# A change to a kernel

A Trainium2 kernel in Tile. Each change is traced through the code before it is run; then its result is given, and at the end why.

## The inputs

From the reference program:

~~~python
kernel_name = 'mk_sandwich_d2_jaxref_r8_c09c84'
~~~

The reference program's inputs, by name, type and shape:

~~~text
L0_attn_x: float32 [16, 512, 128]
L0_attn_w_qkv: float32 [3072, 128]
L0_attn_w_out: float32 [128, 1024]
L0_ffn_centroids: float32 [8, 128]
L0_ffn_ln_g: float32 [128]
L0_ffn_ln_b: float32 [128]
L0_ffn_w1: float32 [8, 128, 512]
L0_ffn_b1: float32 [8, 512]
L0_ffn_w2: float32 [8, 512, 128]
L0_ffn_b2: float32 [8, 128]
L1_attn_Wqkv: float32 [128, 384]
L1_attn_bqkv: float32 [384]
L1_attn_Wout: float32 [128, 128]
L1_attn_bout: float32 [128]
L1_ffn_W1: float32 [128, 512]
L1_ffn_b1: float32 [512]
L1_ffn_quantum_phases: float32 [512]
L1_ffn_quantum_weights_real: float32 [512]
L1_ffn_quantum_weights_imag: float32 [512]
L1_ffn_W2: float32 [512, 128]
L1_ffn_b2: float32 [128]
~~~

## The kernel

This version passes the check below. Parts that the changes do not touch are left out, as marked.

~~~python
import math
from contextlib import ExitStack
import numpy as np
import concourse.bass as bass
import concourse.tile as tile
from concourse import mybir
from concourse._compat import with_exitstack
from concourse.masks import make_identity
F32 = mybir.dt.float32
I32 = mybir.dt.int32
F32R = mybir.dt.float32r
BF16 = mybir.dt.bfloat16
AF = mybir.ActivationFunctionType
ALU = mybir.AluOpType
AX = mybir.AxisListType
PSUM = bass.MemoryType.PSUM
AFTER = mybir.DependencyInfo(mybir.DependencyClass.Sync, mybir.DependencyReason.DATA)
DRAM = bass.MemoryType.DRAM
P = 128
B, T, C = 16, 512, 128
NTB = T // P
NT = B * NTB
LN_EPS = 1e-5
RMS_EPS = 1e-6
H0, D0, WIN = 16, 64, 32
QT = 64
KW = QT + WIN
NEG = -1e30
# ... lines 29 to 37 stand in the diff
TWO_PI = 2.0 * math.pi
INV_2PI = 1.0 / TWO_PI
ROUND = 12582912.0
PI_A = 6.28125
PI_B = TWO_PI - PI_A
PI_IN = 3.1415925
TURN = 6.283185
def constants():
    t = np.arange(T, dtype=np.float32)
    def angles(d):
        inv = (1.0 / np.float32(10000.0) ** (np.arange(0, d, 2, dtype=np.float32) / np.float32(d))).astype(np.float32)
        return np.outer(t, inv).astype(np.float32).T
    a = angles(D0)
    rope0 = np.tile(np.stack([np.cos(a), np.sin(a)], 1), (4, 1, 1))
    a = angles(D1)
    rope1 = np.stack([np.cos(a), np.sin(a)], 1)
    rope1 = np.tile(np.repeat(rope1, H1 // 4, 0), (8, 1, 1))
    q, k = np.arange(QT)[:, None], np.arange(KW)[None, :]
    inside = (k >= q) & (k <= q + WIN)
    mask = np.stack([inside & (k + QT * i >= WIN) for i in range(T // QT)], 1)
    mask = np.where(mask, 0.0, NEG).reshape(QT, NTB, 2, KW).transpose(0, 2, 1, 3)
# ... lines 59 to 72 stand in the diff
        self.tc, self.nc, self.a = tc, tc.nc, a
        self.keep = ctx.enter_context(tc.tile_pool(name="keep", bufs=1))
        self.small = ctx.enter_context(tc.tile_pool(name="small", bufs=3))
    def const(self, shape, name, dtype=F32):
        return self.keep.tile(shape, dtype, name=name, tag=name)
def per_token(ap, n=P):
    return ap.unsqueeze(2).to_broadcast([ap.shape[0], ap.shape[1], n])
def stats(net, x4, name):
    nc, k = net.nc, x4.shape[1]
    st = net.small.tile([P, k, 6], F32, name=f"st_{name}", tag="st")
# ... lines 83 to 87 left out
def coeffs(net, mv, mul, add, name, r=None, nm=None):
    nc, k = net.nc, mv.shape[1]
    v = net.small.tile([P, k], F32, name=f"v_{name}", tag="cv")
    if r is None:
        r = net.small.tile([P, k], F32, name=f"r_{name}", tag="cr")
        nm = net.small.tile([P, k], F32, name=f"nm_{name}", tag="cnm")
    nc.vector.tensor_scalar(v, mv[:, :, 1], mul, add, op0=ALU.mult, op1=ALU.add)
    nc.gpsimd.tensor_tensor(r, v, net.mhalf[:, 0:1].to_broadcast([P, k]), ALU.pow)
    nc.vector.scalar_tensor_tensor(nm, mv[:, :, 0], -1.0, r, op0=ALU.mult, op1=ALU.mult)
    return r, nm
def scaled(net, out4, x4, r, nm):
    for j in range(x4.shape[1]):
        net.nc.vector.tensor_scalar(
            out4[:, j, :], x4[:, j, :], r[:, j : j + 1], nm[:, j : j + 1], op0=ALU.mult, op1=ALU.add
        )
def normed(net, pool, x4, name, mul=1.0, add=LN_EPS):
    r, nm = coeffs(net, stats(net, x4, name), mul, add, name)
    z = pool.tile([P, x4.shape[1], C], F32, name=f"z_{name}", tag="z")
# ... lines 106 to 110 left out
def normed_in(net, x4, name, out, scale=None, mul=1.0, add=LN_EPS):
# ... lines 112 to 120 left out
    nc.vector.tensor_scalar(v, mv[:, :, 1], mul, add, op0=ALU.mult, op1=ALU.add)
    r = net.small.tile([P, k], F32, name=f"r_{name}", tag="cr")
    nc.gpsimd.tensor_tensor(r, v, net.mhalf[:, 0:1].to_broadcast([P, k]), ALU.pow)
    yield 2
    nm = net.small.tile([P, k], F32, name=f"nm_{name}", tag="cnm")
    nc.vector.scalar_tensor_tensor(nm, mv[:, :, 0], -1.0, r, op0=ALU.mult, op1=ALU.mult)
    for j in range(k):
        if scale:
            scale(out[:, j, :], x4[:, j, :], r[:, j : j + 1], nm[:, j : j + 1])
        else:
            nc.gpsimd.tensor_scalar(
                out[:, j, :], x4[:, j, :], r[:, j : j + 1], nm[:, j : j + 1], op0=ALU.mult, op1=ALU.add
            )
def run_due(tasks, now):
    for task in list(tasks):
        if task[0] <= now:
            lag = next(task[1], None)
            if lag is None:
                tasks.remove(task)
            else:
                task[0] = now + lag
def transposed(net, psum, z4, name, tag):
    ps = psum.tile([P, T], F32, name=f"tp_{name}", tag=tag)
    for j in range(z4.shape[1]):
        net.nc.tensor.transpose(ps[:, j * P : (j + 1) * P], z4[:, j, :], net.ident)
    return ps
def setup(net):
    nc, a = net.nc, net.a
    net.x = []
    for b in range(B):
        xb = net.const([P, NTB, C], f"x{b}")
        net.x.append(xb)
    net.load_x = lambda b: nc.sync.dma_start(out=net.x[b], in_=a["L0_attn_x"][b].rearrange("(j p) d -> p j d", p=P))
    net.load_x(0)
    net.ident = net.const([P, P], "ident")
    make_identity(nc, net.ident)
    net.mhalf = net.const([P, 1], "mhalf")
    nc.gpsimd.memset(net.mhalf, -0.5)
    net.ones = net.const([P, P], "ones")
    nc.gpsimd.memset(net.ones, 1.0)
    net.zr = net.const([P, B, NTB], "zr")
# ... lines 162 to 168 stand in the diff
    at = 0
    net.col_at = {}
    for key, n in (
        ("L0_ffn_b1", E * FC), ("L1_ffn_b1", FC), ("L1_ffn_quantum_phases", FC),
        ("L1_ffn_quantum_weights_real", FC), ("L1_ffn_quantum_weights_imag", FC),
        ("L0_ffn_ln_g", 1), ("L0_ffn_ln_b", 1), ("L0_ffn_centroids", E),
    ):
        src = a[key]
        if key == "L0_ffn_b1":
# ... lines 178 to 180 left out
        nc.scalar.dma_start(out=rows[at : at + n, :], in_=src)
        net.col_at[key] = (at, n)
        at += n
    net.cols = net.const([P, P], "pcol")
    with net.tc.tile_pool(name="ps_setup", bufs=1, space=PSUM) as ps:
        pt = ps.tile([P, P], F32, name="pt_cols")
        nc.tensor.transpose(pt, rows, net.ident)
        nc.vector.tensor_copy(net.cols, pt)
    def col(key):
        i, n = net.col_at[key]
        return net.cols[:, i : i + n]
    net.col = col
def windowed_attention(net):
    nc, tc, a = net.nc, net.tc, net.a
    NU, NP, NC = 2 * B, H0 // 4, H0 * D0 // P
    HALF = D0 // 2
    with ExitStack() as ctx:
        wp = ctx.enter_context(tc.tile_pool(name="w0", bufs=1))
        rope = wp.tile([P, 2, T], F32, name="rope0")
        nc.scalar.dma_start(out=rope, in_=a["c_rope0"])
        mask = wp.tile([P, 2, NTB, KW], BF16, name="mask0")
        eye = wp.tile([P, P], BF16, name="eye0")
        nc.vector.tensor_copy(eye, net.ident)
        wqk = wp.tile([P, 2, NG, 2, P], F32, name="wqk")
        wv = wp.tile([P, H0 * D0], F32, name="wv")
        wo = wp.tile([P, NC, C], F32, name="wo0")
        with tc.tile_pool(name="wload", bufs=1) as lp, tc.tile_pool(name="ps_w", bufs=2, space=PSUM) as ps:
# ... lines 208 to 210 left out
            raw = lp.tile([P, 2 * NG, 2, C], F32, name="raw_qk")
# ... lines 212 to 220 left out
            for g in range(NG):
                pt = ps.tile([P, 2, 2, P], F32, name=f"pw_{g}", tag="pw")
# ... lines 223 to 226 left out
            for g in range(NC // 4):
                pt = ps.tile([P, 4, P], F32, name=f"pwv_{g}", tag="pw")
# ... lines 229 to 231 left out
            for g in range(NC // 4):
                pt = ps.tile([P, 4, P], F32, name=f"pwo_{g}", tag="pw")
# ... lines 234 to 245 left out
        tok = ctx.enter_context(tc.tile_pool(name="tok0", bufs=2))
        rp = ctx.enter_context(tc.tile_pool(name="turn0", bufs=2))
        up = ctx.enter_context(tc.tile_pool(name="unit0", bufs=2))
        sp = ctx.enter_context(tc.tile_pool(name="s0", bufs=3))
        dp = ctx.enter_context(tc.tile_pool(name="far0", bufs=3, space=DRAM))
        ps_s = ctx.enter_context(tc.tile_pool(name="ps0_s", bufs=1, space=PSUM))
        ps_q = ctx.enter_context(tc.tile_pool(name="ps0_q", bufs=1, space=PSUM))
        ps_x = ctx.enter_context(tc.tile_pool(name="ps0_x", bufs=3, space=PSUM))
        ps_o = ctx.enter_context(tc.tile_pool(name="ps0_o", bufs=1, space=PSUM))
        xnT, ao, oT, pairs, tasks = {}, {}, {}, {}, []
        def by_scalar(out, x, r, nm):
            nc.scalar.activation(out, x, AF.Identity, bias=nm, scale=r)
        def prepare(b):
# ... lines 259 to 261 left out
            pz = transposed(net, ps_x, z, f"a{b}", "x")
# ... lines 263 to 266 left out
        def project(u, kind, g):
            b, half = divmod(u, 2)
            n = f"{u}_{kind}_{g}"
            ps = ps_q.tile([P, 2, T], F32, name=f"pq_{n}", tag="q")
# ... lines 271 to 278 left out
            far = dp.tile([2, 2, 2, HALF, T], F32, name=f"far_{n}", tag="far")
# ... lines 280 to 283 left out
            at = kind * WIN
# ... lines 285 to 288 left out
        def values(u, j):
            b, half = divmod(u, 2)
            pv = ps_x.tile([P, T], F32, name=f"pv_{u}_{j}", tag="x")
            nc.tensor.matmul(
                pv, lhsT=xnT[b][:, WIN + j * P : WIN + (j + 1) * P], rhs=wv[:, half * T : (half + 1) * T],
                start=True, stop=True,
            )
            nc.scalar.copy(v_odd[u % 2][:, j, :], pv)
            if j == NTB - 1:
                odd, even = v_odd[u % 2], v_even[u % 2]
                nc.sync.dma_start(out=even[:64, 1:, :], in_=odd[64:, : NTB - 1, :])
                nc.sync.dma_start(out=even[64 : 64 + WIN, :, :], in_=odd[:WIN, :, :])
                nc.sync.dma_start(out=even[WIN:64, 0, :], in_=odd[P - WIN :, NTB - 1, :])
        def score(n):
# ... lines 303 to 305 left out
            for c in range(2):
                for r in range(2):
                    at = slice(64 * r, 64 * r + 64)
# ... lines 309 to 312 left out
            for j in range(NTB):
                for c in range(2):
                    t = j * P + c * 64
                    for r in range(2):
                        at = slice(64 * r, 64 * r + 64)
# ... lines 318 to 339 left out
        def turn(n):
            pr = pairs[n]
            prT = sp.tile([P, 2, 2, NTB, QT], F32, name=f"prT_{n}", tag="prT")
            pt = [ps_x.tile([P, 2, NTB, QT], F32, name=f"pt_{n}_{c}", tag="x") for c in range(2)]
            for r in range(2):
                for j in range(NTB):
                    for c in range(2):
                        at = slice(QT * c, QT * c + QT)
# ... lines 348 to 351 left out
        def products(n):
# ... lines 353 to 356 left out
            po = ps_o.tile([P, T], F32, name=f"po_{n}", tag="o")
            for j in range(NTB):
                for c in range(2):
                    v = (v_even, v_odd)[c][u % 2]
                    t = j * P + c * 64
                    for r in range(2):
                        at = (2 * p + r) * D0
                        nc.tensor.matmul(
                            po[D0 * r : D0 * r + D0, t : t + 64], lhsT=v[:KW, j, at : at + D0],
                            rhs=prT[:KW, c, r, j, :], start=True, stop=True,
                        )
            nc.vector.tensor_copy(oT[u][:, p, :], po)
        def project_out(u, part):
            b, half = divmod(u, 2)
            pf = ps_x.tile([P, 2, C], F32, name=f"pf_{u}_{part}", tag="x")
            o = oT[u]
            for i in range(2):
                j = 2 * part + i
# ... lines 375 to 379 left out
            if half == 0 and part == 0:
                ao[b] = tok.tile([P, NTB, C], F32, name=f"ao_{b}", tag="ao")
            to = ao[b][:, 2 * part : 2 * part + 2, :]
            if half == 0:
                nc.scalar.copy(to, pf)
            else:
                nc.vector.tensor_tensor(to, to, pf, ALU.add)
        def close(b):
            xb, o = net.x[b], ao.pop(b)
            yield 1
            yield from normed_in(net, o, f"ao{b}", o)
            nc.gpsimd.tensor_tensor(xb, xb, o, ALU.add)
            yield 1
            mv = stats(net, xb, f"e{b}")
            yield 1
            coeffs(net, mv, 1.0, LN_EPS, f"y{b}", net.yr[:, b, :], net.ynm[:, b, :])
            coeffs(net, mv, 1.0 + LN_EPS, LN_EPS * LN_EPS, f"ez{b}", net.zr[:, b, :], net.znm[:, b, :])
            yield 1
# ... lines 398 to 403 stand in the diff
            nc.scalar.activation(
# ... lines 405 to 418 stand in the diff
            for n in range(-NP - 2, NP * (NU + 2) + 16):
                u, p = divmod(n, NP)
                if 0 <= n - 1 < NP * NU:
                    weigh(n - 1)
                if 0 <= n < NP * NU:
                    score(n)
                ahead, k = divmod(n + NP + 2, NP)
                if ahead < NU:
                    kind, g = ((1, 0), (0, 0), (1, 1), (0, 1))[k]
                    task = project(ahead, kind, g)
                    tasks.append([n + next(task), task])
                if 0 <= u + 1 < NU and p >= 2:
                    values(u + 1, p - 1)
                if p == 0 and 0 <= u - 2 < NU:
                    project_out(u - 2, 1)
                    if u % 2:
                        tasks.append([n, close((u - 2) // 2)])
                if 0 <= n - 2 < NP * NU:
                    products(n - 2)
                if 0 <= n - 1 < NP * NU:
                    turn(n - 1)
                if 0 <= u + 1 < NU and p % 2:
                    values(u + 1, p // 2 * 3)
                if p == 2 and 0 <= u - 1 < NU:
                    project_out(u - 1, 0)
                if p == 0 and u % 2 and (u + 3) // 2 < B:
# ... lines 445 to 605 stand in the diff
    KR = 6 * D1
    with ExitStack() as ctx:
        wp = ctx.enter_context(tc.tile_pool(name="w1", bufs=1))
        raw = wp.tile([P, 3, H1, D1], F32, name="raw1")
        nc.sync.dma_start(out=raw, in_=a["L1_attn_Wqkv"].rearrange("c (s h d) -> c s h d", s=3, h=H1))
        rope = wp.tile([P, 2, T], F32, name="rope1")
        nc.scalar.dma_start(out=rope, in_=a["c_rope1"])
        w = wp.tile([P, 2, 2, 2, 2, HD, HQ], F32, name="wqk1")
        for half in range(2):
            for kind in range(2):
                of = raw[:, kind, :, half * HD : half * HD + HD].rearrange("c (z s r) d -> c r z d s", z=2, r=2)
                for r in range(2):
                    for z in range(2):
                        nc.vector.tensor_copy(w[:, half, kind, r, z], of[:, r, z])
        bias = wp.tile([P, 2], F32, name="bias1")
        bq = a["L1_attn_bqkv"].rearrange("(k z s r d o) -> k r z d s o", k=3, z=2, s=HQ, r=2, o=1)
        for half in range(2):
            for kind in range(2):
                for r in range(2):
                    for z in range(2):
                        at = ((kind * 2 + r) * 2 + z) * HD * HQ
                        nc.scalar.dma_start(
                            out=bias[at : at + HD * HQ, half : half + 1],
                            in_=bq[kind, r, z, half * HD : half * HD + HD],
                        )
        vbias = wp.tile([P, 1, H1 * D1], F32, name="vbias")
        nc.sync.dma_start(
            out=vbias[:, 0, :], in_=a["L1_attn_bqkv"].rearrange("(o n) -> o n", o=1)[:, 2 * C :].to_broadcast([P, C])
        )
        wo = wp.tile([P, C], F32, name="wo1")
        nc.sync.dma_start(out=wo, in_=a["L1_attn_Wout"])
        bout = wp.tile([P, 1, C], F32, name="bout")
        nc.sync.dma_start(
            out=bout[:, 0, :], in_=a["L1_attn_bout"].rearrange("(o c) -> o c", o=1).to_broadcast([P, C])
        )
        ones_row = net.ones[: H1, :]
        qs = [wp.tile([P, HQ, T], F32R, name=f"qs{i}") for i in range(5)]
        ks = [wp.tile([P, HQ, T], F32R, name=f"ks{i}") for i in range(5)]
# ... lines 644 to 656 left out
        dp = ctx.enter_context(tc.tile_pool(name="far1", bufs=2, space=DRAM))
        tok = ctx.enter_context(tc.tile_pool(name="tok1", bufs=2))
        rp = ctx.enter_context(tc.tile_pool(name="rope1p", bufs=1))
        op = ctx.enter_context(tc.tile_pool(name="out1", bufs=1))
        up = ctx.enter_context(tc.tile_pool(name="unit1", bufs=2))
        ep = ctx.enter_context(tc.tile_pool(name="e1", bufs=12))
        ps_s = ctx.enter_context(tc.tile_pool(name="ps1_s", bufs=2, space=PSUM))
        ps_e = ctx.enter_context(tc.tile_pool(name="ps1_e", bufs=3, space=PSUM))
        ps_o = ctx.enter_context(tc.tile_pool(name="ps1_o", bufs=1, space=PSUM))
# ... lines 666 to 669 left out
        def arrive(b):
            xb = net.x[b]
            hb = tok.tile([P, NTB, C], F32, name=f"hb_{b}", tag="fo")
            for j in range(NTB):
                n = b * NTB + j
                nc.gpsimd.indirect_dma_start(
                    out=hb[:, j, :], out_offset=None, in_=net.back,
                    in_offset=bass.IndirectOffsetOnAxis(ap=net.slots[:, n : n + 1], axis=0),
# ... lines 678 to 689 left out
        def project(b):
# ... lines 691 to 693 left out
            pz = two_banks(f"tp_f{b}")[:, 0, :]
# ... lines 695 to 700 left out
            ps = two_banks(f"pqk_{b}")
# ... lines 702 to 800 left out
                e = ep.tile([P, T], F32, name=f"ex_{b}_{k}_{r}", tag="ex")
# ... lines 802 to 821 left out
            sc = op.tile([P, T * H1 // P], F32, name=f"sc_{b}", tag="sc")
# ... lines 823 to 829 left out
            far = dp.tile([H1, 1, T], F32, name=f"far_{b}", tag="far")
# ... lines 831 to 844 left out
        heaps, nms, outs, weights, tasks = {}, {}, [], [], []
# ... lines 846 to 869 left out
def sine_ffn(net, out):
    nc, tc, a = net.nc, net.tc, net.a
    with ExitStack() as ctx:
        wp = ctx.enter_context(tc.tile_pool(name="w2", bufs=1))
        w1 = wp.tile([P, FF], F32, name="w1f")
        nc.sync.dma_start(out=w1, in_=a["L1_ffn_W1"])
        w2 = wp.tile([P, FC, C], F32, name="w2f")
        nc.sync.dma_start(out=w2, in_=a["L1_ffn_W2"].rearrange("(f p) d -> p f d", p=P))
        b2 = wp.tile([P, C], F32, name="b2f")
        nc.sync.dma_start(out=b2, in_=a["L1_ffn_b2"].rearrange("(o c) -> o c", o=1).to_broadcast([P, C]))
        b1, theta = net.col("L1_ffn_b1"), net.col("L1_ffn_quantum_phases")
        wr, wi = net.col("L1_ffn_quantum_weights_real"), net.col("L1_ffn_quantum_weights_imag")
        def column(name):
            return wp.tile([P, FC], F32, name=name)
# ... lines 884 to 905 left out
        nc.vector.scalar_tensor_tensor(base, b1, 0.1, r, op0=ALU.mult, op1=ALU.add)
        nc.vector.tensor_scalar(base, base, INV_2PI, None, op0=ALU.mult)
        tok = ctx.enter_context(tc.tile_pool(name="tok2", bufs=3))
        hp = ctx.enter_context(tc.tile_pool(name="hidden2", bufs=2))
        up = ctx.enter_context(tc.tile_pool(name="unit2", bufs=5))
        ps_t = ctx.enter_context(tc.tile_pool(name="ps2_t", bufs=1, space=PSUM))
        ps_h = ctx.enter_context(tc.tile_pool(name="ps2_h", bufs=5, space=PSUM))
        ps_o = ctx.enter_context(tc.tile_pool(name="ps2_o", bufs=2, space=PSUM))
# ... lines 914 to 916 left out
        def enter(b):
# ... lines 918 to 920 left out
            pz = transposed(net, ps_t, z, f"g{b}", "t")
            zTs[b] = tok.tile([P, T], F32, name=f"zT2_{b}", tag="zT")
            nc.scalar.copy(zTs[b], pz)
        def hidden(b, f):
            u = f"{b}_{f}"
            if f == 0:
                hTs[b] = hp.tile([P, FC, T], F32, name=f"hT2_{b}", tag="hT")
            ph = ps_h.tile([P, T], F32, name=f"ph2_{u}", tag="h")
            nc.tensor.matmul(ph, lhsT=w1[:, f * P : (f + 1) * P], rhs=zTs[b], start=True, stop=True)
            turns = up.tile([P, T], F32, name=f"turns_{u}", tag="turns")
            nc.scalar.activation(turns, ph, AF.Identity, bias=base[:, f : f + 1], scale=0.1 * INV_2PI)
            yield 1
            whole = up.tile([P, T], F32, name=f"whole_{u}", tag="whole")
            nc.vector.tensor_scalar(whole, turns, ROUND, -ROUND, op0=ALU.add, op1=ALU.add)
            nc.gpsimd.tensor_tensor(turns, turns, whole, ALU.subtract)
            yield 1
            nc.scalar.activation(turns, turns, AF.Sin, scale=TURN)
            yield 1
            nc.vector.scalar_tensor_tensor(whole, turns, amp[:, f : f + 1], ph, op0=ALU.mult, op1=ALU.add)
            yield 1
            nc.scalar.activation(hTs[b][:, f, :], whole, AF.Relu, bias=b1[:, f : f + 1])
        def leave(b):
            xb, hT = net.x[b], hTs[b]
            po = ps_o.tile([P, NTB, C], F32, name=f"po2_{b}", tag="o")
            for j in range(NTB):
                for f in range(FC):
                    nc.tensor.matmul(
                        po[:, j, :], lhsT=hT[:, f, j * P : (j + 1) * P], rhs=w2[:, f, :],
                        start=(f == 0), stop=(f == FC - 1),
                    )
                yield 1
            o = tok.tile([P, NTB, C], F32, name=f"go_{b}", tag="go")
            nc.vector.tensor_tensor(o, po, b2.unsqueeze(1).to_broadcast([P, NTB, C]), ALU.add)
# ... lines 954 to 957 left out
        tasks = []
        with tc.manual_schedule():
            for now in range(-6, FC * B + 20):
                b, f = divmod(now, FC)
                if 0 <= b < B:
                    tasks.append([now, hidden(b, f)])
                for at, what in ((6, enter), (-FC - 4, leave)):
                    b, f = divmod(now + at, FC)
                    if f == 0 and 0 <= b < B:
                        tasks.append([now, what(b)])
                run_due(tasks, now)
            assert not tasks
@with_exitstack
# ... lines 971 to 978 stand in the diff
    for _ in attention:
        pass
    sine_ffn(net, out)
def kernel(**inputs):
    import concourse.bacc as bacc
    from concourse.bass_utils import run_bass_kernel_spmd as run
    nc = bacc.Bacc("TRN2", target_bir_lowering=False, num_devices=1)
    arrays, a = {}, {}
    for name, x in {**inputs, **constants()}.items():
        x = np.ascontiguousarray(x)
        arrays[f"in_{name}_dram"] = x
        a[name] = nc.dram_tensor(f"in_{name}_dram", x.shape, mybir.dt.from_np(x.dtype), kind="ExternalInput").ap()
    out = nc.dram_tensor("out_dram", (B, T, C), F32, kind="ExternalOutput").ap()
# ... lines 992 to 995 left out
~~~

## The check

Each version is built for the chip and then run in the instruction-level simulator with its race detector on. The run must end, and the outputs must be finite and agree with the reference within bounds. A version can fail by a data race, a semaphore race, a deadlock, NaN or inf, wrong values, a read of memory that it has not written, or a refusal by the build. The simulator fills memory that was never written with NaN and refuses most reads of bytes that still belong to an earlier tile. Tile gives a tile its slot at its first write; tiles of one tag take their slots in the order in which the code first writes them, while other ready work may be reordered; a deadlock over slots is found when the kernel is built. The race detector takes semaphore waits and drains, with what follows from them, as order. Queue order serves between TensorE's matmuls and transposes, except in the row-tile case below; on another engine it does not order a compute instruction's write after an earlier compute instruction's read, whatever the distance. It also counts as data races, when nothing orders them, two engines on one PSUM bank and 32-partition quadrant, reads included; two matmuls from different row tiles of one tiling mode into one bank and quadrant; and two Pool instructions in which different Q7 cores both read or both write the same 16 partitions, the cores being counted from each operand's start partition. A wait on an engine's compute instruction covers its earlier compute instructions. Most reads of SBUF or PSUM bytes last written under another tensor's name are refused, padding included.

## Change 1, to the kernel above

~~~diff
--- before.py
+++ after.py
@@ -29,9 +29,11 @@
 E, FF = 8, 512
 CAP = B * T // E
 FC = FF // P
-SHIFTS = list(range(27, -1, -3))
-NC0 = 3
-NCR = 7
+SHIFTS = list(range(29, 1, -3)) + [0]
+NR = len(SHIFTS)
+NCAND = 8
+HR = 32
+FAR = 3.4028234663852886e38
 H1, D1 = 16, 8
 NG, NJ, PADH = 4, 4, 32
 SCALE1 = D1 ** -0.5
@@ -59,14 +61,24 @@
     mask = np.concatenate([mask, mask])
     i = np.arange(P)
     tri = i[:, None] < i[None, :]
-    cand = [0xBFFFFFFF, 0x00000000, 0x40000000]
-    for s in SHIFTS:
-        cand += [j << s for j in range(1, NCR + 1)]
-    cand = np.tile(np.array(cand, np.uint32).view(np.int32), (P, 1))
+    c, g = i // B, i % B
+    u = (c.astype(np.uint32) << SHIFTS[0]).astype(np.uint32)
+    first = np.where(u >> 31, u ^ np.uint32(1 << 31), ~u)
+    steps = [first] + [np.where(c < 4, c, 0) << x if x == 0 else c << x for x in SHIFTS[1:]]
+    steps = np.stack(steps, 1).astype(np.uint32).view(np.int32)
+    cc = np.arange(NCAND)
+    weight = np.stack([np.where((cc > 0) & ((cc < 4) | (x > 0)), 2.0 ** x, 0.0) for x in SHIFTS])
+    weight = np.tile(weight.reshape(1, -1), (P, 1))
+    pick = c[:, None] == cc[None, :]
+    same = c[:, None] == c[None, :]
+    lower = same & (g[:, None] < g[None, :])
+    hr = np.tile(np.arange(HR)[None, :], (P, 1))
+    slot = i[:, None] + P * cc[None, :]
+    route = np.concatenate([weight, pick, same, lower, tri, hr, hr + 1, slot, i[:, None]], 1)
     f = np.float32
     return {
         "c_rope0": rope0.astype(f), "c_rope1": rope1.astype(f), "c_mask": mask.astype(f),
-        "c_tri": tri.astype(f), "c_cand": cand,
+        "c_steps": steps, "c_route": route.astype(f),
     }
 class Net:
     def __init__(self, ctx, tc, a):
@@ -162,7 +174,6 @@
     net.znm = net.const([P, B, NTB], "znm")
     net.yr = net.const([P, B, NTB], "yr")
     net.ynm = net.const([P, B, NTB], "ynm")
-    net.scores = net.const([P, E, NT], "scores")
     net.slots = net.const([P, NT], "slots", I32)
     rows = net.const([P, P], "prow")
     nc.gpsimd.memset(rows, 0.0)
@@ -398,6 +409,7 @@
             z = tok.tile([P, NTB, C], F32, name=f"z_e{b}", tag="z")
             for j in range(NTB):
                 by_scalar(z[:, j, :], xb[:, j, :], net.zr[:, b, j : j + 1], net.znm[:, b, j : j + 1])
+            nc.sync.dma_start(out=net.seen[b * T : b * T + T, :].rearrange("(j p) d -> p j d", p=P), in_=z)
             yield 2
             pz = transposed(net, ps_x, z, f"e{b}", "x")
             nT = tok.tile([P, T], F32, name=f"nT_{b}", tag="nT")
@@ -405,14 +417,11 @@
                 nT, pz, AF.Identity, bias=net.col("L0_ffn_ln_b"), scale=net.col("L0_ffn_ln_g")
             )
             yield 1
-            pe = ps_x.tile([P, NTB, E], F32, name=f"pe_{b}", tag="x")
-            for j in range(NTB):
-                nc.tensor.matmul(
-                    pe[:, j, :], lhsT=nT[:, j * P : (j + 1) * P], rhs=net.col("L0_ffn_centroids"), start=True, stop=True
-                )
-            nc.vector.tensor_copy(
-                net.scores[:, :, b * NTB : (b + 1) * NTB].rearrange("p e j -> p j e"), pe
-            )
+            pe = ps_x.tile([E, T], F32, name=f"pe_{b}", tag="x")
+            nc.tensor.matmul(pe, lhsT=net.col("L0_ffn_centroids"), rhs=nT, start=True, stop=True)
+            sc = tok.tile([E, T], F32, name=f"sc_{b}", tag="sc")
+            nc.vector.tensor_copy(sc, pe)
+            nc.sync.dma_start(out=net.scores[:, b, :], in_=sc)
         with tc.manual_schedule():
             for _ in prepare(0):
                 pass
@@ -445,161 +454,278 @@
                     tasks.append([n, prepare((u + 3) // 2)])
                 run_due(tasks, n)
             assert not tasks
-def assignment(net):
-    nc, tc, a = net.nc, net.tc, net.a
-    with ExitStack() as ctx:
-        kp = ctx.enter_context(tc.tile_pool(name="route", bufs=1))
-        rp = ctx.enter_context(tc.tile_pool(name="round", bufs=2))
-        ps = ctx.enter_context(tc.tile_pool(name="ps_route", bufs=2, space=PSUM))
-        cand = kp.tile([P, NC0 + NCR * len(SHIFTS)], I32, name="cand")
-        nc.sync.dma_start(out=cand, in_=a["c_cand"])
-        tri = kp.tile([P, P], F32, name="tri")
-        nc.sync.dma_start(out=tri, in_=a["c_tri"])
-        ones = kp.tile([P, E * NT], F32, name="ones_row")
-        nc.gpsimd.memset(ones, 1.0)
-        free = kp.tile([P, NT], F32, name="free")
-        nc.gpsimd.memset(free, 1.0)
-        take = kp.tile([P, E, NT], F32, name="take")
-        def reached(score, f, n, name):
-            cmp = rp.tile([P, n, NT], F32, name=f"cmp_{name}", tag=f"cmp{n}")
-            nc.vector.tensor_tensor(
-                cmp, score.unsqueeze(1).to_broadcast([P, n, NT]), f.unsqueeze(2).to_broadcast([P, n, NT]), ALU.is_ge
-            )
-            cnt = rp.tile([P, n], F32, name=f"cnt_{name}", tag=f"cnt{n}")
-            nc.vector.tensor_reduce(cnt, cmp, AX.X, ALU.add)
-            tot = ps.tile([P, n], F32, name=f"tot_{name}", tag="tot")
-            nc.tensor.matmul(tot, lhsT=net.ones, rhs=cnt, start=True, stop=True)
-            ok = rp.tile([P, n], F32, name=f"ok_{name}", tag=f"ok{n}")
-            got = rp.tile([P, 1], F32, name=f"got_{name}", tag="got")
-            nc.vector.tensor_scalar(ok, tot, float(CAP), None, op0=ALU.is_ge, op1=ALU.add, accum_out=got)
-            return got
-        def before(x, n, name):
-            inside = ps.tile([P, n], F32, name=f"in_{name}", tag="inside")
-            nc.tensor.matmul(inside, lhsT=tri, rhs=x, start=True, stop=True)
-            whole = ps.tile([P, n], F32, name=f"wh_{name}", tag="whole")
-            nc.tensor.matmul(whole, lhsT=net.ones, rhs=x, start=True, stop=True)
-            upto = rp.tile([P, n], F32, name=f"up_{name}", tag=f"upto{n}")
-            nc.vector.tensor_tensor_scan(upto, ones[:, :n], whole, 0.0, op0=ALU.mult, op1=ALU.add)
-            nc.vector.tensor_tensor(upto, upto, whole, ALU.subtract)
-            nc.vector.tensor_tensor(upto, upto, inside, ALU.add)
-            return upto
-        for e in range(E - 1):
-            own = net.scores[:, e, :]
-            gone = rp.tile([P, NT], F32, name=f"gone_{e}", tag="gone")
-            nc.vector.tensor_scalar(gone, free, -1.0, 3.4028234663852886e38, op0=ALU.add, op1=ALU.mult)
-            score = rp.tile([P, NT], F32, name=f"score_{e}", tag="score")
-            nc.vector.tensor_tensor(score, own, gone, ALU.add)
-            got = reached(score, cand[:, :NC0].bitcast(F32), NC0, f"{e}")
-            flip = rp.tile([P, 1], I32, name=f"flip_{e}", tag="flip")
-            nc.vector.tensor_scalar(flip, got, 2.0, -1.0, op0=ALU.is_ge, op1=ALU.add)
-            odd = rp.tile([P, 1], F32, name=f"odd_{e}", tag="odd")
-            nc.vector.scalar_tensor_tensor(odd, flip, -2.0, got, op0=ALU.mult, op1=ALU.add)
-            cur = rp.tile([P, 1], I32, name=f"cur_{e}", tag="cur")
-            nc.vector.tensor_scalar(cur, odd, -2.0, float(2 ** 30), op0=ALU.add, op1=ALU.mult)
-            for n, shift in enumerate(SHIFTS):
-                c = cand[:, NC0 + NCR * n : NC0 + NCR * (n + 1)]
-                f = rp.tile([P, NCR], I32, name=f"f_{e}_{n}", tag="f")
-                nc.vector.tensor_scalar(f, c, cur, flip, op0=ALU.bitwise_or, op1=ALU.bitwise_xor)
-                got = reached(score, f.bitcast(F32), NCR, f"{e}_{n}")
-                bits = rp.tile([P, 1], I32, name=f"bits_{e}_{n}", tag="bits")
-                nc.vector.tensor_scalar(bits, got, float(2 ** shift), None, op0=ALU.mult)
-                new = rp.tile([P, 1], I32, name=f"cur_{e}_{n}", tag="cur")
-                nc.vector.tensor_tensor(new, cur, bits, ALU.bitwise_or)
-                cur = new
-            least = rp.tile([P, 1], I32, name=f"least_{e}", tag="least")
-            nc.vector.tensor_tensor(least, cur, flip, ALU.bitwise_xor)
-            th = least.bitcast(F32)
-            above = rp.tile([P, NT], F32, name=f"above_{e}", tag="above")
-            n_above = rp.tile([P, 1], F32, name=f"n_above_{e}", tag="n_above")
-            nc.vector.scalar_tensor_tensor(above, own, th, free, op0=ALU.is_gt, op1=ALU.mult, accum_out=n_above)
-            equal = rp.tile([P, NT], F32, name=f"equal_{e}", tag="equal")
-            nc.vector.scalar_tensor_tensor(equal, own, th, free, op0=ALU.is_equal, op1=ALU.mult)
-            tot = ps.tile([P, 1], F32, name=f"tot_above_{e}", tag="tot")
-            nc.tensor.matmul(tot, lhsT=net.ones, rhs=n_above, start=True, stop=True)
-            open_ = rp.tile([P, 1], F32, name=f"open_{e}", tag="open")
-            nc.vector.tensor_scalar(open_, tot, -1.0, float(CAP), op0=ALU.mult, op1=ALU.add)
-            rank = before(equal, NT, f"eq{e}")
-            nc.vector.scalar_tensor_tensor(equal, rank, open_, equal, op0=ALU.is_lt, op1=ALU.mult)
-            nc.vector.tensor_tensor(take[:, e, :], above, equal, ALU.add)
-            nc.vector.tensor_tensor(free, free, take[:, e, :], ALU.subtract)
-        nc.vector.tensor_copy(take[:, E - 1, :], free)
-        flat = take.rearrange("p e n -> p (e n)")
-        place = before(flat, E * NT, "slot")
-        nc.vector.tensor_tensor(place, place, flat, ALU.mult)
-        slot = rp.tile([P, NT], F32, name="slot_f", tag="slot_f")
-        nc.vector.tensor_reduce(slot, place.rearrange("p (e n) -> p n e", e=E), AX.X, ALU.add)
-        nc.vector.tensor_copy(net.slots, slot)
 def experts(net):
     nc, tc, a = net.nc, net.tc, net.a
     HT = CAP // 2
+    NS = CAP // P
     with ExitStack() as ctx:
-        dp = ctx.enter_context(tc.tile_pool(name="dram_e", bufs=1, space=DRAM))
-        sent = dp.tile([B * T, C], F32, name="sent")
-        back = net.back
-        zp = ctx.enter_context(tc.tile_pool(name="ez", bufs=4))
-        assignment(net)
-        kp = ctx.enter_context(tc.tile_pool(name="ek", bufs=1))
-        wp = ctx.enter_context(tc.tile_pool(name="ew", bufs=3))
-        ep = ctx.enter_context(tc.tile_pool(name="ee", bufs=2))
-        b2 = kp.tile([P, E, C], F32, name="b2_all")
-        nc.sync.dma_start(
-            out=b2, in_=a["L0_ffn_b2"].rearrange("(o e) d -> o e d", o=1).to_broadcast([P, E, C])
-        )
-        scattered = []
-        for b in range(B):
-            z = zp.tile([P, NTB, C], F32, name=f"z_s{b}", tag="z")
-            for j in range(NTB):
-                nc.scalar.activation(
-                    z[:, j, :], net.x[b][:, j, :], AF.Identity,
-                    bias=net.znm[:, b, j : j + 1], scale=net.zr[:, b, j : j + 1],
+        kp = ctx.enter_context(tc.tile_pool(name="route", bufs=1))
+        fp = ctx.enter_context(tc.tile_pool(name="field", bufs=1))
+        dp = ctx.enter_context(tc.tile_pool(name="field2", bufs=2))
+        op = ctx.enter_context(tc.tile_pool(name="own", bufs=2))
+        rp = ctx.enter_context(tc.tile_pool(name="round", bufs=2))
+        wp = ctx.enter_context(tc.tile_pool(name="ew", bufs=2))
+        xp = ctx.enter_context(tc.tile_pool(name="ex", bufs=2))
+        ep = ctx.enter_context(tc.tile_pool(name="ee", bufs=1))
+        ps_c = ctx.enter_context(tc.tile_pool(name="ps_c", bufs=2, space=PSUM))
+        ps_r = ctx.enter_context(tc.tile_pool(name="ps_r", bufs=1, space=PSUM))
+        ps_i = ctx.enter_context(tc.tile_pool(name="ps_i", bufs=1, space=PSUM))
+        ps_t = ctx.enter_context(tc.tile_pool(name="ps_et", bufs=1, space=PSUM))
+        ps_h = ctx.enter_context(tc.tile_pool(name="ps_eh", bufs=2, space=PSUM))
+        ps_o = ctx.enter_context(tc.tile_pool(name="ps_eo", bufs=1, space=PSUM))
+        with tc.manual_schedule():
+            steps = kp.tile([P, NR], I32, name="steps")
+            nc.scalar.dma_start(out=steps, in_=a["c_steps"])
+            widths = [NR * NCAND, NCAND, P, P, P, HR, HR, NS, 1]
+            route = kp.tile([P, sum(widths)], F32, name="route_c")
+            nc.scalar.dma_start(out=route, in_=a["c_route"])
+            at = np.cumsum([0] + widths)
+            weight, pick, same, lower, tri, hr0, hr1, slot_no, row_no = (
+                route[:, at[i] : at[i + 1]] for i in range(len(widths))
+            )
+            owns = {}
+            def load_own(e):
+                owns[e] = op.tile([P, T], F32, name=f"own_{e}", tag="own")
+                nc.scalar.dma_start(
+                    out=owns[e],
+                    in_=net.scores[e].rearrange("(o b) t -> o b t", o=1).to_broadcast([NCAND, B, T]),
                 )
-            for j in range(NTB):
-                n = b * NTB + j
-                one = nc.gpsimd.indirect_dma_start(
-                    out=sent, out_offset=bass.IndirectOffsetOnAxis(ap=net.slots[:, n : n + 1], axis=0),
-                    in_=z[:, j, :], in_offset=None,
-                )
-                tc.declare_no_dep(one.ins, group="scatter", reason="rows of different tokens")
-                tc.add_to_no_dep_group("scatter", one.ins)
-                scattered.append(one.ins.name)
-        with tc.tile_pool(name="ps_et", bufs=2, space=PSUM) as ps_t, tc.tile_pool(
-            name="ps_eh", bufs=3, space=PSUM
-        ) as ps_h, tc.tile_pool(name="ps_eo", bufs=3, space=PSUM) as ps_o:
+            load_own(0)
+            load_own(1)
+            b2 = kp.tile([P, E, C], F32, name="b2_all")
+            nc.sync.dma_start(
+                out=b2, in_=a["L0_ffn_b2"].rearrange("(o e) d -> o e d", o=1).to_broadcast([P, E, C])
+            )
+            ones = fp.tile([P, T], F32, name="ones_row")
+            nc.gpsimd.memset(ones, 1.0)
+            gone = fp.tile([P, T], F32, name="gone")
+            nc.gpsimd.memset(gone, 0.0)
+            slots = kp.tile([P, NT], F32, name="slots_f")
+            nc.gpsimd.memset(slots, 0.0)
             b1 = net.col("L0_ffn_b1")
-            for e in range(E):
+            weights = {}
+            def load_weights(e):
                 w1 = wp.tile([P, FF], F32, name=f"w1_{e}", tag="w1")
                 nc.sync.dma_start(out=w1, in_=a["L0_ffn_w1"][e])
                 w2 = wp.tile([P, FC, C], F32, name=f"w2_{e}", tag="w2")
                 nc.sync.dma_start(out=w2, in_=a["L0_ffn_w2"][e].rearrange("(f p) d -> p f d", p=P))
-                for h in range(2):
-                    u = f"{e}_{h}"
-                    at = e * CAP + h * HT
-                    xe = ep.tile([P, HT // P, C], F32, name=f"xe_{u}", tag="xe")
-                    read = nc.sync.dma_start(out=xe, in_=sent[at : at + HT, :].rearrange("(j p) d -> p j d", p=P))
-                    for name in scattered:
-                        tc.add_manual_dep(read.ins, name, AFTER)
-                    pz = transposed(net, ps_t, xe, f"x{u}", "t")
-                    xT = ep.tile([P, HT], F32, name=f"xT_{u}", tag="xT")
-                    nc.vector.tensor_scalar(
-                        xT, pz, net.col("L0_ffn_ln_g"), net.col("L0_ffn_ln_b"), op0=ALU.mult, op1=ALU.add
+                weights[e] = w1, w2
+            def serve(e, take):
+                yield 1
+                pt = ps_r.tile([P, NTB, B], F32, name=f"pt_{e}", tag="r")
+                for q in range(NTB):
+                    nc.tensor.transpose(pt[:, q, :], take[:B, q * P : (q + 1) * P], net.ident[:B, :B])
+                tk = rp.tile([P, NT], F32, name=f"tk_{e}", tag="tk")
+                nc.scalar.copy(tk.rearrange("p (g q) -> p q g", q=NTB), pt)
+                yield 1
+                pc = ps_r.tile([P, 2, NT], F32, name=f"pc_{e}", tag="r")
+                nc.tensor.matmul(pc[:, 0, :], lhsT=tri, rhs=tk, start=True, stop=True)
+                nc.tensor.matmul(pc[:, 1, :], lhsT=net.ones, rhs=tk, start=True, stop=True)
+                upto = rp.tile([P, NT], F32, name=f"upto_{e}", tag="upto")
+                yield 1
+                nc.vector.tensor_tensor_scan(upto, ones[:, :NT], pc[:, 1, :], 0.0, op0=ALU.mult, op1=ALU.add)
+                rank = rp.tile([P, NT], F32, name=f"rank_{e}", tag="rank")
+                nc.vector.tensor_tensor(rank, upto, pc[:, 1, :], ALU.subtract)
+                yield 1
+                nc.vector.tensor_tensor(rank, rank, pc[:, 0, :], ALU.add)
+                nc.vector.scalar_tensor_tensor(rank, rank, 1.0, tk, op0=ALU.add, op1=ALU.mult)
+                yield 1
+                hi = rp.tile([P, NT], F32, name=f"hi_{e}", tag="hi")
+                nc.vector.tensor_scalar(
+                    hi, rank, 1.0 / HR, -1.0 / HR - 0.5 * (HR - 1) / HR, op0=ALU.mult, op1=ALU.add
+                )
+                nc.vector.tensor_scalar(hi, hi, ROUND, -ROUND, op0=ALU.add, op1=ALU.add)
+                lo = rp.tile([P, NT], F32, name=f"lo_{e}", tag="lo")
+                nc.vector.scalar_tensor_tensor(lo, hi, -float(HR), rank, op0=ALU.mult, op1=ALU.add)
+                is_lo = fp.tile([P, NT, HR], BF16, name=f"is_lo_{e}", tag="is_lo")
+                nc.gpsimd.tensor_tensor(
+                    is_lo, per_token(lo, HR), hr1.unsqueeze(1).to_broadcast([P, NT, HR]), ALU.subtract
+                )
+                nc.scalar.activation(is_lo, is_lo, AF.Square)
+                nc.scalar.activation(is_lo, is_lo, AF.Relu, bias=1.0, scale=-1.0)
+                is_hi = fp.tile([P, NT, HR], BF16, name=f"is_hi_{e}", tag="is_hi")
+                part = NT // 4
+                for i in range(4):
+                    n = slice(part * i, part * (i + 1))
+                    yield 1
+                    nc.vector.tensor_tensor(
+                        is_hi[:, n, :], per_token(hi[:, n], HR),
+                        hr0.unsqueeze(1).to_broadcast([P, part, HR]), ALU.is_equal
                     )
-                    hT = ep.tile([P, FC, HT], F32, name=f"hT_{u}", tag="hT")
-                    for f in range(FC):
-                        ph = ps_h.tile([P, HT], F32, name=f"ph_{u}_{f}", tag="h")
-                        nc.tensor.matmul(ph, lhsT=w1[:, f * P : (f + 1) * P], rhs=xT, start=True, stop=True)
+                    nc.scalar.activation(is_hi[:, n, :], is_hi[:, n, :], AF.Copy, scale=row_no)
+                yield 1
+                before = fp.tile([P, NS, NT], BF16, name=f"before_{e}", tag="before")
+                nc.vector.tensor_tensor(
+                    before, upto.unsqueeze(1).to_broadcast([P, NS, NT]), per_token(slot_no, NT), ALU.is_le
+                )
+                yield 1
+                nn = rp.tile([P, NS], F32, name=f"nn_{e}", tag="nn")
+                nc.vector.tensor_reduce(nn, before, AX.X, ALU.add)
+                nc.vector.scalar_tensor_tensor(tk, tk, float(e * CAP - 1), rank, op0=ALU.mult, op1=ALU.add)
+                pi = ps_i.tile([P, NS], F32, name=f"pi_{e}", tag="i")
+                for i in range(NT // 8):
+                    for n in range(8 * i, 8 * i + 8):
+                        for k in range(NTB):
+                            nc.tensor.matmul(
+                                pi[HR * k : HR * (k + 1), :], lhsT=is_lo[:, n, :], rhs=is_hi[:, n, k::NTB],
+                                start=(n == 0), stop=(n == NT - 1),
+                            )
+                    if i == 0:
+                        nc.gpsimd.tensor_tensor(slots, slots, tk, ALU.add)
+                    yield 1
+                idx = kp.tile([P, NS], I32, name=f"idx_{e}", tag=f"idx_{e}")
+                nc.vector.scalar_tensor_tensor(idx, nn, float(P), pi, op0=ALU.mult, op1=ALU.add)
+                while done[0] < e - 1:
+                    yield 1
+                xe = xp.tile([P, NS, C], F32, name=f"xe_{e}", tag="xe")
+                for i in range(NS):
+                    nc.gpsimd.indirect_dma_start(
+                        out=xe[:, i, :], out_offset=None, in_=net.seen,
+                        in_offset=bass.IndirectOffsetOnAxis(ap=idx[:, i : i + 1], axis=0),
+                    )
+                    if i % 2:
+                        yield 1
+                yield 3
+                fetched.append((e, xe))
+            fetched, done = [], [0]
+            def values():
+                pieces = 0
+                def piece(*args, **kw):
+                    nonlocal pieces
+                    nc.tensor.matmul(*args, **kw)
+                    pieces += 1
+                    return pieces % 3 == 0
+                for e in range(E):
+                    while not fetched:
+                        yield
+                    which, xe = fetched.pop(0)
+                    assert which == e
+                    w1, w2 = weights[e]
+                    for h in range(2):
+                        u = f"{e}_{h}"
+                        pz = transposed(net, ps_t, xe[:, 4 * h : 4 * h + 4, :], f"x{u}", "t")
+                        xT = ep.tile([P, HT], F32, name=f"xT_{u}", tag="xT")
                         nc.scalar.activation(
-                            hT[:, f, :], ph, AF.Gelu_apprx_tanh, bias=b1[:, e * FC + f : e * FC + f + 1]
+                            xT, pz, AF.Identity, bias=net.col("L0_ffn_ln_b"), scale=net.col("L0_ffn_ln_g")
                         )
-                    ho = ep.tile([P, HT // P, C], F32, name=f"ho_{u}", tag="ho")
-                    for j in range(HT // P):
-                        po = ps_o.tile([P, C], F32, name=f"po_{u}_{j}", tag="o")
+                        yield
+                        hT = ep.tile([P, FC, HT], F32, name=f"hT_{u}", tag="hT")
                         for f in range(FC):
-                            nc.tensor.matmul(
-                                po, lhsT=hT[:, f, j * P : (j + 1) * P], rhs=w2[:, f, :],
-                                start=(f == 0), stop=(f == FC - 1),
+                            ph = ps_h.tile([P, HT], F32, name=f"ph_{u}_{f}", tag="h")
+                            for j in range(HT // P):
+                                if piece(
+                                    ph[:, j * P : (j + 1) * P], lhsT=w1[:, f * P : (f + 1) * P],
+                                    rhs=xT[:, j * P : (j + 1) * P], start=True, stop=True,
+                                ) and j < HT // P - 1:
+                                    yield
+                            nc.scalar.activation(
+                                hT[:, f, :], ph, AF.Gelu_apprx_tanh, bias=b1[:, e * FC + f : e * FC + f + 1]
                             )
-                        nc.vector.tensor_tensor(ho[:, j, :], po, b2[:, e, :], ALU.add)
-                    nc.scalar.dma_start(out=back[at : at + HT, :].rearrange("(j p) d -> p j d", p=P), in_=ho)
+                        po = ps_o.tile([P, HT // P, C], F32, name=f"po_{u}", tag="o")
+                        for j in range(HT // P):
+                            for f in range(FC):
+                                if piece(
+                                    po[:, j, :], lhsT=hT[:, f, j * P : (j + 1) * P], rhs=w2[:, f, :],
+                                    start=(f == 0), stop=(f == FC - 1),
+                                ):
+                                    yield
+                        ho = ep.tile([P, HT // P, C], F32, name=f"ho_{u}", tag="ho")
+                        nc.vector.tensor_tensor(ho, po, b2[:, e : e + 1, :].to_broadcast([P, HT // P, C]), ALU.add)
+                        at = e * CAP + h * HT
+                        nc.sync.dma_start(
+                            out=net.back[at : at + HT, :].rearrange("(j p) d -> p j d", p=P), in_=ho
+                        )
+                    done[0] += 1
+                    if e + 2 < E:
+                        load_weights(e + 2)
+            load_weights(0)
+            load_weights(1)
+            tasks, now = [], 0
+            worker = values()
+            def count(score, f, name):
+                hit = dp.tile([P, T], BF16, name=f"hit_{name}", tag="hit")
+                cnt = rp.tile([P, 1], F32, name=f"cnt_{name}", tag="cnt")
+                nc.vector.tensor_scalar(hit, score, f.bitcast(F32), None, op0=ALU.is_ge, op1=ALU.add, accum_out=cnt)
+                tot = ps_c.tile([P, NCAND], F32, name=f"tot_{name}", tag="tot")
+                nc.tensor.matmul(tot, lhsT=cnt.to_broadcast([P, P]), rhs=pick, start=True, stop=True)
+                return tot
+            score = owns[0]
+            for e in range(E - 1):
+                f, cur = steps[:, 0:1], None
+                pre = None
+                for r in range(NR):
+                    name = f"{e}_{r}"
+                    tot = count(score, f, name)
+                    if r:
+                        new = rp.tile([P, 1], I32, name=f"cur_{name}", tag="cur")
+                        nc.vector.tensor_tensor(new, cur, bits, ALU.bitwise_xor)
+                        cur = new
+                    if r == 0:
+                        if e + 1 < E - 1:
+                            pre = fp.tile([P, T], F32, name=f"pre_{e}", tag="pre")
+                            nc.gpsimd.tensor_tensor(pre, owns.pop(e + 1), gone, ALU.add)
+                    run_due(tasks, now)
+                    next(worker)
+                    now += 1
+                    enough = rp.tile([P, NCAND], F32, name=f"enough_{name}", tag="enough")
+                    got = rp.tile([P, 1], F32, name=f"got_{name}", tag="got")
+                    nc.vector.scalar_tensor_tensor(
+                        enough, tot, float(CAP), weight[:, NCAND * r : NCAND * (r + 1)], op0=ALU.is_ge, op1=ALU.mult,
+                        accum_out=got,
+                    )
+                    bits = rp.tile([P, 1], I32, name=f"bits_{name}", tag="bits")
+                    if r == 0:
+                        nc.vector.tensor_scalar(bits, got, -2.0 ** 31, None, op0=ALU.add)
+                        flip = rp.tile([P, 1], I32, name=f"flip_{name}", tag="flip")
+                        nc.vector.tensor_scalar(
+                            flip, bits, 31, 1, op0=ALU.arith_shift_right, op1=ALU.logical_shift_right
+                        )
+                        cur = flip
+                    else:
+                        nc.vector.tensor_scalar(bits, got, 1.0, None, op0=ALU.mult)
+                    f = rp.tile([P, 1], I32, name=f"f_{name}", tag="f")
+                    if r + 1 < NR:
+                        nc.vector.tensor_scalar(
+                            f, steps[:, r + 1 : r + 2], bits, cur, op0=ALU.bitwise_xor, op1=ALU.bitwise_xor
+                        )
+                    else:
+                        nc.vector.tensor_tensor(f, cur, bits, ALU.bitwise_xor)
+                if e + 2 < E - 1:
+                    load_own(e + 2)
+                th = f.bitcast(F32)
+                n2 = rp.tile([P, 2], F32, name=f"n2_{e}", tag="n2")
+                above = dp.tile([P, T], F32, name=f"above_{e}", tag="above")
+                nc.vector.tensor_scalar(above, score, th, None, op0=ALU.is_gt, op1=ALU.add, accum_out=n2[:, 0:1])
+                equal = fp.tile([P, T], F32, name=f"equal_{e}", tag="equal")
+                nc.vector.tensor_scalar(equal, score, th, None, op0=ALU.is_equal, op1=ALU.add, accum_out=n2[:, 1:2])
+                pn = ps_c.tile([P, 1], F32, name=f"pn_{e}", tag="tot")
+                nc.tensor.matmul(pn, lhsT=same, rhs=n2[:, 0:1], start=True, stop=False)
+                nc.tensor.matmul(pn, lhsT=lower, rhs=n2[:, 1:2], start=False, stop=True)
+                upto = fp.tile([P, T], F32, name=f"upto_eq{e}", tag="upto_eq")
+                nc.vector.tensor_tensor_scan(upto, ones, equal, 0.0, op0=ALU.mult, op1=ALU.add)
+                if pre is not None:
+                    nc.vector.scalar_tensor_tensor(pre, above, -FAR, pre, op0=ALU.mult, op1=ALU.add)
+                open_ = rp.tile([P, 1], F32, name=f"open_{e}", tag="open")
+                nc.vector.tensor_scalar(open_, pn, -1.0, float(CAP), op0=ALU.mult, op1=ALU.add)
+                nc.vector.scalar_tensor_tensor(equal, upto, open_, equal, op0=ALU.is_le, op1=ALU.mult)
+                if pre is not None:
+                    score = dp.tile([P, T], F32, name=f"score_{e + 1}", tag="score")
+                    nc.vector.scalar_tensor_tensor(score, equal, -FAR, pre, op0=ALU.mult, op1=ALU.add)
+                nc.gpsimd.tensor_tensor(above, above, equal, ALU.add)
+                take = dp.tile([P, T], F32, name=f"take_{e}", tag="take")
+                nc.scalar.activation(take, above, AF.Copy, scale=-FAR)
+                nc.gpsimd.tensor_tensor(gone, gone, take, ALU.add)
+                tasks.append([now, serve(e, above)])
+            rest = dp.tile([P, T], F32, name="rest", tag="above")
+            nc.vector.tensor_scalar(rest, gone, 0.0, None, op0=ALU.is_equal)
+            tasks.append([now + NR, serve(E - 1, rest)])
+            going = True
+            while tasks or going:
+                run_due(tasks, now)
+                for _ in range(2):
+                    going = next(worker, "done") is None
+                now += 1
+            nc.vector.tensor_copy(net.slots, slots)
 def full_attention(net):
     nc, tc, a = net.nc, net.tc, net.a
     HS, HQ, HD = H1 // 2, H1 // 4, D1 // 2
@@ -971,8 +1097,11 @@
 def sandwich(ctx: ExitStack, tc: tile.TileContext, a: dict, out: bass.AP):
     net = Net(ctx, tc, a)
     setup(net)
+    far = ctx.enter_context(tc.tile_pool(name="dram", bufs=1, space=DRAM))
+    net.seen = far.tile([B * T, C], F32, name="seen")
+    net.scores = far.tile([E, B, T], F32, name="scores")
+    net.back = far.tile([B * T, C], F32, name="back")
     windowed_attention(net)
-    net.back = ctx.enter_context(tc.tile_pool(name="dram", bufs=1, space=DRAM)).tile([B * T, C], F32, name="back")
     attention = full_attention(net)
     next(attention)
     experts(net)
~~~

### Trace

1. The hunks, in the diff's order.
   - Constants: `SHIFTS` becomes 29, 26, ..., 2, 0, so `NR` = 11. `NCAND` = 8, `HR` = 32, `FAR` is new.
   - `constants()`: `c_tri` and `c_cand` go; `c_steps` [128, 11] int32 and `c_route` [128, 553] fp32 arrive.
   - `setup`: the SBUF tile `scores` goes.
   - `close(b)`: z is stored to DRAM `net.seen`. `pe` becomes [8, 512], is copied to `sc` and stored to `net.scores`.
   - `assignment` is removed. `experts` is rewritten under `manual_schedule`, with pools route, field (bufs=1), field2, own, round, ew, ex, ee and six PSUM pools.
   - `sandwich`: three DRAM tiles are made before the attention.

2. Constants. `route` needs 88+8+128+128+128+32+32+8+1 = 553 columns; the concatenation has 88+8+3*128+32+32+8+1 = 553. In `steps`, partition p has c = p//16. The first thresholds for c = 1..7 are 0xDFFFFFFF, 0xBFFFFFFF, 0x9FFFFFFF, 0, 0x20000000, 0x40000000, 0x60000000, ascending as floats. For c = 0 the pattern is 0xFFFFFFFF, a NaN used as the scalar of `is_ge`. Its compare yields 0 and its weight is 0, so no value carries it on. Whether a NaN scalar operand alone trips a check is not shown.

3. Threshold search. `got` at r=0 is k*2^29, and `got - 2^31` fits int32 for k = 0..7. `flip` is 0x7FFFFFFF for a negative value and 0 otherwise. `steps ^ bits ^ cur` then gives the candidates in float order. For r=1 `bits` = k<<26, and `new = cur ^ bits` is formed from the previous round's bits. At r=10 (x=0) only c<4 counts, which covers the last two bits. The final `f = cur ^ bits` is the threshold.

4. Count. `tot[m, cc]` sums `cnt` over the 16 partitions with c == cc, through `pick`; counts up to 8192 are exact in fp32. `owns[e]` puts batch b on partition 16c+b, which matches g = p % 16.

5. New DRAM sources. `net.seen` rows 512b..512b+511 are written in `close(b)` for all 16 b, and `net.scores[:, b, :]` as well. Both happen before `experts` reads them under the same names, so no row is left unwritten.

6. PSUM. Banks: 2+1+1+1+2+1 = 8. `pi` groups use quadrants k = 0..3 of one bank. Does one `start=(n == 0)` clear another's bits? The Trainium skill's PSUM page gives the clear per bank and written quadrant, so the four groups are independent. K is 128 in all, so no two row tiles meet.

7. Slot arithmetic. Rank 1 gives hi = round(-0.484) = 0, lo = 1. Rank 32 gives round(0.484) = 0, lo = 32. Rank 0 gives hi = -1, which matches no `hr0`. Slot 128i+32k+l lands at `pi[32k+l, i]`, matching `slot_no`. `nn*128 + row` is the token index. The values hold.

8. Interleaving of `serve`. `tasks.append([now, serve(e, above)])` comes after 11 rounds, so serve(e) first runs at now = 11(e+1), and serve(e+1) starts 11 ticks later. `run_due` runs each task once per tick, since each lag is 1. The steps of serve(e), relative to its start:
   - 0: the first yield.
   - 1: `pt`, `tk`. 2: `pc`. 3: scan. 4: rank.
   - 5: `hi`, `lo`, first write of `is_lo`.
   - 6 to 9: the four parts of `is_hi`.
   - 10: `before`.
   - 11 to 18: matmul groups i = 0..7, all reading `is_lo` and `is_hi`.
   - 19: `idx`.

9. Does any tag with too few buffers overlap? `tk`, `rank`, `upto`, `hi`, `nn` have two slots and lives below 22 ticks: `nn` runs from 11 to 19. `before` lives 10 to 11 and its successor comes at 21. `pi` lives 11 to 19 and its successor comes at 22. `ps_r` is last read at step 4 and next used at 12. These close.

10. `is_lo` and `is_hi` are in `fp`, with bufs=1. For e=0, serve(0) starts at tick 11, so `is_lo_0` is written at 16 and `is_hi_0` at 17. Their last readers, group i=7, are traced at tick 29. Serve(1) starts at 22. It writes `is_lo_1` at tick 27 and `is_hi_1` at tick 28. Both first writes stand in the code before the last reads of the tiles whose only slot they need.

11. Could the engines still get past this, with only the writer delayed? At tick 28 (e=2, r=6), `run_due` traces group i=6 and then the VectorE `is_equal` into `is_hi_1`. That VectorE write must wait for the release of `is_hi_0`, hence for TensorE group i=7. At tick 29 the order is `count(...)` first, whose VectorE `tensor_scalar` writes `hit` and `cnt`, then the `tot` matmul, then `run_due` with group i=7. TensorE has `tot` of tick 29 ahead of group i=7. `tot` needs `cnt`, and `cnt` stands behind the blocked `is_hi_1` write on VectorE. The ring is `is_hi_1` write -> group i=7 -> `tot` -> `cnt` -> `is_hi_1` write. The GpSimd write of `is_lo_1` waits on the same group.

12. Could reordering break the ring? The block is under `tc.manual_schedule()`, which is taken to hold each engine to the written order. Only freedom to move group i=7 above `tot`, or `cnt` above `is_hi_1`, would open it. Was the tick count sound? The yield inside the `is_hi` loop precedes each part, the one after the loop precedes `before`, and eight group yields follow. The last reader is at step 18 against the successor's 11+5 and 11+6, so the margin is short by two ticks and one tick.

13. Remaining places. The worker waits in `while not fetched` with plain yields, and `done[0] < e - 1` is met through ticks, so the generators do not block each other. The SBUF total cannot be formed, since the lines of `full_attention` with its other tiles are left out.

14. Forecast. The arithmetic, DRAM sources and PSUM groups close. The single-slot `is_lo`/`is_hi` tags are taken by serve(1) before serve(0) has issued its last matmuls, and the in-order queues close a ring. A slot deadlock is found at the build, ahead of any run-time fault. The remaining doubt is how strictly the manual schedule keeps the order.

Verdict before the run: it deadlocks (chance of passing: 14 in 100).

### Result

The version deadlocked.

~~~text
DeadlockException: Deadlock detected!
Tile is_lo_1_15054 (needed by I-15055, InstTensorTensor from kernel.py::541) is waiting for a slot of tag 'is_lo' of pool 'field' (bufs=1); all of that tag's slots are held by is_lo_0_14643.
Tile is_hi_1_15058 (needed by I-15105, InstTensorTensor from kernel.py::551) is waiting for a slot of tag 'is_hi' of pool 'field' (bufs=1); all of that tag's slots are held by is_hi_0_14647.
If the tiles on a line above must be live at the same time, raise bufs= for their tag or give some of them another tag.
  line 1121, in kernel: with tile.TileContext(nc) as tc:
~~~

## Trying a fix

Steps 10 and 11 found it: `is_lo_1` and `is_hi_1` are the writes at steps 5 and 6 of serve(1), ticks 27 and 28, while `is_lo_0` and `is_hi_0` are read until tick 29. Sixteen `n` per matmul group end those reads at tick 25, without another slot.

~~~diff
--- before.py
+++ after.py
@@ -564,6 +564,6 @@
                 nc.vector.scalar_tensor_tensor(tk, tk, float(e * CAP - 1), rank, op0=ALU.mult, op1=ALU.add)
                 pi = ps_i.tile([P, NS], F32, name=f"pi_{e}", tag="i")
-                for i in range(NT // 8):
-                    for n in range(8 * i, 8 * i + 8):
+                for i in range(NT // 16):
+                    for n in range(16 * i, 16 * i + 16):
                         for k in range(NTB):
                             nc.tensor.matmul(
~~~

Four groups run at steps 11 to 14. The next `serve` writes `is_lo` at relative tick 16 and `is_hi` at 17, so the last readers now stand two and three ticks earlier. All 64 values of `n` remain, with the same start and stop flags, and no SBUF is added. The remaining risk is a later fault hidden by the build stop, such as the NaN threshold, a race or an SBUF total resting on left-out lines. Chance of passing: 69 in 100.

The patched version produced NaN or inf.

~~~text
NonfiniteError: steps_14341 has 16 nan elements, 12.5%
~~~

### A second try, on top of the first

The first try's cause held: the build now ends, the slot deadlock is gone and a hidden fault shows. The message counts 16 NaN in `steps`, 12.5% of one 128-row column. `count` reads `steps[:, 0:1]` through `f.bitcast(F32)` in round 0. Partitions 0 to 15 have `c` = 0, so `u` = 0 and `first` = `~u` = 0xFFFFFFFF, a NaN; the other seven classes are finite. Step 2 met this pattern and left its effect open. The change set it off with `first = np.where(u >> 31, ...)`. The class has `weight` 0, since `cc > 0` fails, so its count decides nothing; a repair only has to supply a finite pattern there, which the host table can do. Later rounds form `f` from `got`, never from this entry, and make a NaN only for k = 0 or 7.

~~~diff
--- before.py
+++ after.py
@@ -64,5 +64,5 @@
     c, g = i // B, i % B
     u = (c.astype(np.uint32) << SHIFTS[0]).astype(np.uint32)
-    first = np.where(u >> 31, u ^ np.uint32(1 << 31), ~u)
+    first = np.where(c == 0, np.uint32(0), np.where(u >> 31, u ^ np.uint32(1 << 31), ~u))
     steps = [first] + [np.where(c < 4, c, 0) << x if x == 0 else c << x for x in SHIFTS[1:]]
     steps = np.stack(steps, 1).astype(np.uint32).view(np.int32)
~~~

Class 0 now compares with 0.0 and its count is still multiplied by 0, so `got` is unchanged. At least 2048 tokens are open in each search, so k is at least 1 for ordinary scores, and k = 7 would need a threshold near 3.7e19; later patterns stay finite. Memory and schedule are untouched. What weighs against it is that the run stopped at the first count, so races or wrong values further on remain unseen. Chance of passing: 77 in 100.

The patched version passed the check.

The run confirms both patches together, though the patched version was not run on a chip. The first cures the deadlock; it gives up the finer interleaving of the `pi` matmuls. Two slots per tag would also cover the overlap, but that needs more SBUF. The second only quiets the check: weight 0 discards class 0's count whatever the compare gives, so `got` is as before. Any finite pattern would have served there. The arithmetic of the change stands.

## Why change 1 failed

Under the written order kept by `tc.manual_schedule()`, a tile waits for the last use of the tile that holds its slot, and that use must not stand behind the waiting write through any queue. Before the change there was no such schedule in `experts` and no one-hot tile built by an overlapping `serve`.

The second rule is the checker's: a NaN in the scalar operand of a count is refused, even where the weight makes its result irrelevant. The old candidate list began with 0xBFFFFFFF, 0 and 0x40000000, all finite, so the first round read no NaN.

On a chip. The build stops while the instructions are being ordered, so no program exists and nothing reaches a chip.

The trace in hindsight. The forecast was right, and the cause is the real one. Steps 10 and 11 decided it; their ticks recount correctly, and shortening the read span alone removed the deadlock.

Step 8 is false in "since each lag is 1": `serve` also has `yield 3` before `fetched.append((e, xe))`. That yield comes after `idx`, so none of the ticks used changes.

Step 12 rested on a reading of how strictly `manual_schedule` keeps order, and the result is consistent with it. The NaN scalar that step 2 left open does trip a check: it was a second fault that the build stop had hidden. The space total that step 13 could not form is settled by the patched version, which passed without adding or removing any SBUF tile.

To carry over. When staggered generators share a pool tag under a manual schedule, count the ticks from a tile's first write to its last read. If that exceeds `bufs` times the stagger, look for a later user of the slot that blocks an engine which the last read depends on. Read host-made bit patterns as floats too: a NaN can be refused even where its result has weight 0.
